# A change to a kernel

A Trainium2 kernel in raw Bass for eight cores. Each change is traced through the code before it is run; then its result is given, and at the end why.

## The inputs

From the reference program:

~~~python
kernel_name = 'mk_seq_postln_d1_jaxref_4096_555321'
def setup_inputs(seed: int = 0):
    np.random.seed(seed)
    _w = jnp.asarray
    def _L0_attn_setup():
        import jax, jax.numpy as jnp
        import numpy as np
        BLOCK_H = 32
        BLOCK_W = 32
        N_FEAT = 4096
        K_FEAT = 4096
        key = jax.random.key(seed)
        k1, k2, k3 = jax.random.split(key, 3)
        data = jax.random.normal(k1, (4, 1024, K_FEAT), dtype=jnp.float32)
        weight = jax.random.normal(k2, (N_FEAT, K_FEAT), dtype=jnp.float32) * 0.02
        nb, kb = (N_FEAT // BLOCK_H, K_FEAT // BLOCK_W)
        block_pattern = jax.random.randint(k3, (nb, kb), 0, 2, dtype=jnp.int32)
        mask = jnp.repeat(jnp.repeat(block_pattern, BLOCK_H, axis=0), BLOCK_W, axis=1)
        return {'data': data, 'weight': weight, 'mask': mask}
    _L0_attn_in = _L0_attn_setup()
    def _L0_ffn_setup():
        import jax, jax.numpy as jnp
        import numpy as np
        OUT, IN = (4096, 4096)
        PACKED = (OUT * IN + 1) // 2
        def _dequant_weight(weight_packed, scale, zero_point):
            low = (weight_packed & 15).astype(jnp.float32)
            high = (weight_packed >> 4 & 15).astype(jnp.float32)
            unpacked = jnp.stack([low, high], axis=1).reshape(-1)
            w = unpacked[:OUT * IN].reshape(OUT, IN)
            return (w - zero_point) * scale
        key = jax.random.key(seed)
        k1, k2, k3, k4, k5 = jax.random.split(key, 5)
        x = jax.random.normal(k1, (4, 2048, IN), dtype=jnp.float32)
        weight_packed = jax.random.randint(k2, (PACKED,), 0, 256, dtype=jnp.int32)
        scale = jax.random.uniform(k3, (OUT, 1), dtype=jnp.float32) * 0.01 + 0.0001
        zero_point = jax.random.uniform(k4, (OUT, 1), dtype=jnp.float32) * 8.0
        bias = jax.random.normal(k5, (OUT,), dtype=jnp.float32) * 0.02
        return {'x': x, 'weight_packed': weight_packed, 'scale': scale, 'zero_point': zero_point, 'bias': bias}
    _L0_ffn_in = _L0_ffn_setup()
    _d = {
        "L0_attn_data": _L0_attn_in["data"],
        "L0_attn_weight": _L0_attn_in["weight"],
        "L0_attn_mask": _L0_attn_in["mask"],
        "L0_ffn_weight_packed": _L0_ffn_in["weight_packed"],
        "L0_ffn_scale": _L0_ffn_in["scale"],
        "L0_ffn_zero_point": _L0_ffn_in["zero_point"],
        "L0_ffn_bias": _L0_ffn_in["bias"],
    }
    _x0 = _d["L0_attn_data"]
    _d["L0_attn_data"] = jax.random.normal(jax.random.fold_in(jax.random.key(seed), 1), (2, 4096, 4096), dtype=_x0.dtype)
    del _x0
    return _d
~~~

## The kernel

This version passes the check below.

~~~python
import numpy as np
from contextlib import ExitStack
import concourse.bass as bass
import concourse.mybir as mybir
from concourse.bass_utils import run_bass_kernel_spmd
F32 = mybir.dt.float32
BF16 = mybir.dt.bfloat16
I32 = mybir.dt.int32
AF = mybir.ActivationFunctionType
ALU = mybir.AluOpType
AX = mybir.AxisListType
N_CORES = 8
KAPPA = 0.5 ** 0.5
def build_program(D, SC):
    assert D == 4096 and SC == 1024
    C = 32
    HW = 512
    NV0 = 1
    NCG = 8
    NCH = 8
    nc = bass.Bass("TRN2", target_bir_lowering=False,
                   dynamic_dma_scratch_size=1024)
    t_xk = nc.dram_tensor("xk", [NCG, 128, 4 * SC], F32, kind="ExternalInput")
    t_w0 = nc.dram_tensor("w0", [NCG, 128, 512 * NV0], F32, kind="ExternalInput")
    t_w1 = nc.dram_tensor("w1", [C - NV0, 2, 128, 2048], F32, kind="ExternalInput")
    t_mk = nc.dram_tensor("mk", [C, 2, 128, 2048], I32, kind="ExternalInput")
    t_pk = nc.dram_tensor("pk", [NCH, 8, 64, 2048], I32, kind="ExternalInput")
    t_szb = nc.dram_tensor("szb", [NCH, 3 * HW], F32, kind="ExternalInput")
    t_sh = nc.dram_tensor("sh", [128, 1], I32, kind="ExternalInput")
    t_out = nc.dram_tensor("out", [SC, D], F32, kind="ExternalOutput")
    with ExitStack() as st_:
        E = st_.enter_context
        xbuf = E(nc.sbuf_tensor("xbuf", [128, 2 * C * HW], BF16))
        hbuf = E(nc.sbuf_tensor("hbuf", [128, 2 * C * HW], BF16))
        ring = E(nc.sbuf_tensor("ring", [128, 20480], F32))
        acc = E(nc.sbuf_tensor("acc", [128, 3072], F32))
        ones = E(nc.sbuf_tensor("ones", [128, 128], F32))
        invd = E(nc.sbuf_tensor("invd", [128, 1], F32))
        one1 = E(nc.sbuf_tensor("one1", [128, 1], F32))
        epsk = E(nc.sbuf_tensor("epsk", [128, 1], F32))
        bmr = E(nc.sbuf_tensor("bmr", [128, 2 * 2 * C], F32))
        bm = E(nc.sbuf_tensor("bm", [128, 4 * C], F32))
        shs = E(nc.sbuf_tensor("shs", [128, 1], I32))
        epsc = E(nc.sbuf_tensor("epsc", [128, 1], F32))
        mv1 = E(nc.sbuf_tensor("mv1", [128, 16], F32))
        nv1 = E(nc.sbuf_tensor("nv1", [128, 8], F32))
        rr1 = E(nc.sbuf_tensor("rr1", [128, 8], F32))
        esum = E(nc.sbuf_tensor("esum", [128, 8], F32))
        st2 = E(nc.sbuf_tensor("st2", [128, 128], F32))
        red2 = E(nc.sbuf_tensor("red2", [128, 16], F32))
        mv2 = E(nc.sbuf_tensor("mv2", [128, 16], F32))
        nv2 = E(nc.sbuf_tensor("nv2", [128, 8], F32))
        rr2 = E(nc.sbuf_tensor("rr2", [128, 8], F32))
        nm2 = E(nc.sbuf_tensor("nm2", [128, 8], F32))
        ring_bf = ring.bitcast(BF16)
        ring_i = ring.bitcast(I32)
        hst = hbuf.bitcast(F32)
        x_i = xbuf.bitcast(I32)
        x_f = xbuf.bitcast(F32)
        h_i = hbuf.bitcast(I32)
        ps = [E(nc.psum_tensor("ps%d" % i, [128, HW], F32)) for i in range(8)]
        RB_WM, RB_WR, RB_MR = 0, 32768, 57344
        def f32_at(byte, n):
            return ring[:, byte // 4: byte // 4 + n]
        def i32_at(byte, n):
            return ring_i[:, byte // 4: byte // 4 + n]
        def bf_at(byte, n):
            return ring_bf[:, byte // 2: byte // 2 + n]
        def wm_w(v, c):
            o = 4096 * (v % 4) + 128 * c
            return ring_bf[:, o: o + 128]
        def xt(h, c):
            o = C * HW * h + HW * c
            return xbuf[:, o: o + HW]
        def ht(h, v):
            o = C * HW * h + HW * v
            return hbuf[:, o: o + HW]
        def slab(v):
            return bf_at(RB_WR + 1024 * v, HW) if v < 24 else bf_at(1024 * (v - 24), HW)
        def slab4(k):
            return bf_at(RB_WR + 4096 * k, 4 * HW) if k < 6 else bf_at(4096 * (k - 6), 4 * HW)
        def hct(j, n):
            o = D * j + HW * n
            return xbuf[:, o: o + HW]
        def tmp(t):
            return f32_at(8192 + 2048 * t, HW)
        def fout(j, half):
            b = 16384 if j % 2 == 0 else RB_MR
            return f32_at(b + 8192 * half, 2048)
        def bcrow(n, r):
            o = 1536 * (n % 2) + HW * r
            return acc[:, o: o + HW]
        def acc_s(h):
            return acc[:, HW * h: HW * (h + 1)]
        def acc_q(h):
            return acc[:, SC + HW * h: SC + HW * (h + 1)]
        def acc_e(h):
            o = (4 * D * h + 3072) // 2
            return x_f[:, o: o + HW]
        def sqb(i):
            return acc[:, 2 * SC + HW * (i % 2): 2 * SC + HW * (i % 2 + 1)]
        def junk(t):
            return bf_at(8192 + 2048 * t, HW)
        mbs = tmp(3)
        def idx(v, h):
            if v < C - 4:
                return 2 * v + h
            return 2 * (C - 4) + 4 * h + (v - (C - 4))
        vh = sorted(((v, h) for v in range(C) for h in range(2)), key=lambda a: idx(*a))
        def bank1(v, h):
            return (2 * v + h) % 8
        BANK2 = (2, 4, 6, 1, 5, 7, 0, 3)
        def sem(name):
            return E(nc.semaphore(name))
        q_sh = sem("q_shift")
        q_x = [sem("q_x%d" % i) for i in range(4)]
        q_m = [sem("q_mask%d" % i) for i in range(3)]
        q_w = [sem("q_w%d" % i) for i in range(3)]
        q_pk = [sem("q_packed%d" % i) for i in range(3)]
        q_bc = [sem("q_rows%d" % i) for i in range(2)]
        q_tr = [sem("q_transposed%d" % i) for i in range(NCH)]
        q_out = [sem("q_out%d" % i) for i in range(4)]
        s_cst = sem("s_constants")
        s_az = sem("s_acc_zeroed")
        s_red = sem("s_mask_reduced")
        s_bm = sem("s_block_mask")
        s_xc = sem("s_x_cast")
        s_rt = sem("s_x_regrouped")
        s_wf = sem("s_w_masked")
        s_g1 = sem("s_gemm1")
        s_ev = sem("s_h_evicted")
        s_sq = sem("s_h_squared")
        s_as = sem("s_acc_sum")
        s_aq = sem("s_acc_squares")
        s_mb = sem("s_mean_bcast")
        s_mc = sem("s_mean_copied")
        s_st = sem("s_stats_columns")
        s_sc = sem("s_stats_scaled")
        s_nv = sem("s_negvar1")
        s_ln = sem("s_logvar1")
        s_r = sem("s_rstd1")
        s_cen = sem("s_h_centered")
        s_ea = sem("s_acc_centered")
        s_em = sem("s_centered_cols")
        s_es = sem("s_centered_sum")
        s_zs = sem("s_zero_scaled")
        s_un = sem("s_unpacked")
        s_cast = sem("s_slab_cast")
        s_slab = sem("s_slab_free")
        s_g2 = sem("s_gemm2")
        s_a, s_b, s_c, s_x2 = sem("s_epi_scale"), sem("s_epi_zero"), sem("s_epi_res"), sem("s_epi_x2")
        s_q2 = sem("s_squares2")
        s_red2, s_mv2, s_nv2 = sem("s_sums2"), sem("s_means2"), sem("s_negvar2")
        s_ln2, s_r2, s_nm2 = sem("s_logvar2"), sem("s_rstd2"), sem("s_shift2")
        s_fa, s_fv = sem("s_final_scalar"), sem("s_final_vector")
        blk = E(nc.Block())
        @blk.sync
        def _(e):
            def load_mask(i):
                if i >= 3:
                    e.wait_ge(s_red, i - 2)
                e.dma_start(out=i32_at(RB_MR + 8192 * (i % 3), 2048),
                            in_=t_mk.ap()[i // 2, i % 2]).then_inc(q_m[i % 3], 16)
            def load_x(g):
                if g >= 4:
                    e.wait_ge(s_xc, g - 3)
                e.dma_start(out=hst[:, 4096 * (g % 4): 4096 * (g % 4 + 1)],
                            in_=t_xk.ap()[g]).then_inc(q_x[g % 4], 16)
            def load_w0(g):
                if g >= 3:
                    e.wait_ge(s_wf, g - 2)
                e.dma_start(out=f32_at(RB_WR + 8192 * (g % 3), 512 * NV0),
                            in_=t_w0.ap()[g]).then_inc(q_w[g % 3], 16)
            def load_w(v, j):
                i = NCG + 2 * (v - NV0) + j
                e.wait_ge(s_wf, i - 2)
                e.dma_start(out=f32_at(RB_WR + 8192 * (i % 3), 2048),
                            in_=t_w1.ap()[v - NV0, j]).then_inc(q_w[i % 3], 16)
            def load_rows(n):
                if n < 2:
                    e.wait_ge(s_st, 2)
                    e.wait_ge(s_mb, 2)
                    e.wait_ge(s_aq, 2 * C)
                else:
                    e.wait_ge(s_x2, 8 * (n - 1))
                e.dma_start(out=acc[:, 1536 * (n % 2): 1536 * (n % 2 + 1)],
                            in_=bass.AP(t_szb, 1536 * n, [[0, 128], [1, 1536]])
                            ).then_inc(q_bc[n % 2], 16)
            def transpose_h(n):
                for h in range(2):
                    e.wait_ge(s_g1, 60 + 4 * h)
                    if n >= 6:
                        e.wait_ge(s_em, h + 1)
                    for v in range(4 * n, 4 * n + 4):
                        e.wait_ge(s_cen, C * h + v + 1)
                        dst = bass.AP(xbuf, 4 * D * h + 128 * v,
                                      [[2 * C * HW, 128], [D, 4], [1, 128]])
                        e.dma_start_transpose(out=dst, in_=ht(h, v)).then_inc(q_tr[n], 16)
            e.dma_start(out=shs[:], in_=t_sh.ap()).then_inc(q_sh, 16)
            for i in range(2 * NV0):
                load_mask(i)
            for g in range(NCG):
                load_x(g)
                load_w0(g)
            for v in range(NV0, C):
                load_mask(2 * v)
                load_mask(2 * v + 1)
                load_w(v, 0)
                load_w(v, 1)
            transpose_h(0)
            load_rows(0)
            load_rows(1)
            transpose_h(1)
            for n in range(2, NCH):
                load_rows(n)
                transpose_h(n)
            for j in range(8):
                for half in range(2):
                    if j < 7:
                        e.wait_ge(s_fa, 2 * j + half + 1)
                    elif half == 0:
                        e.wait_ge(s_fv, 1)
                    else:
                        e.wait_ge(s_fa, 15)
                    e.dma_start(out=t_out.ap()[128 * j: 128 * (j + 1),
                                               2048 * half: 2048 * (half + 1)],
                                in_=fout(j, half)).then_inc(q_out[2 * (j % 2) + half], 16)
            for i in range(4):
                e.wait_ge(q_out[i], 64)
        @blk.gpsimd
        def _(e):
            e.memset(acc[:, 0: 2 * SC], 0.0).then_inc(s_az, 1)
            e.wait_ge(s_az, 1)
            def add_stats(i):
                v, h = vh[i]
                e.wait_ge(s_ev, i + 1)
                if v > 0:
                    e.wait_ge(s_as, idx(v - 1, h) + 1)
                e.tensor_tensor(acc_s(h), acc_s(h), ht(h, v), ALU.add).then_inc(s_as, 1)
                e.wait_ge(s_sq, i + 1)
                if v > 0:
                    e.wait_ge(s_aq, idx(v - 1, h) + 1)
                e.tensor_tensor(acc_q(h), acc_q(h), sqb(i), ALU.add).then_inc(s_aq, 1)
            def add_centered(h, v):
                e.wait_ge(s_cen, C * h + v + 1)
                if v == 1:
                    e.wait_ge(s_g1, 60 + 4 * h)
                    e.tensor_tensor(acc_e(h), ht(h, 0), ht(h, 1), ALU.add).then_inc(s_ea, 1)
                else:
                    e.wait_ge(s_ea, (C - 1) * h + v - 1)
                    e.tensor_tensor(acc_e(h), acc_e(h), ht(h, v), ALU.add).then_inc(s_ea, 1)
            def scale_zero(n):
                e.wait_ge(q_bc[n % 2], 16 * (n // 2 + 1))
                e.tensor_tensor(bcrow(n, 1), bcrow(n, 1), bcrow(n, 0), ALU.mult).then_inc(s_zs, 1)
            for i in range(2 * C - 4):
                add_stats(i)
            for t in range(4):
                add_stats(2 * C - 4 + t)
                for v in range(5 * t + 1, 5 * t + 6):
                    add_centered(0, v)
            for v in range(21, C):
                add_centered(0, v)
            scale_zero(0)
            for v in range(1, C):
                add_centered(1, v)
            for n in range(1, NCH):
                scale_zero(n)
        @blk.vector
        def _(e):
            def reduce_mask(i):
                e.wait_ge(q_m[i % 3], 16 * (i // 3 + 1))
                src = i32_at(RB_MR + 8192 * (i % 3), 2048).rearrange("p (b n) -> p b n", b=2)
                e.tensor_reduce(bmr[:, 2 * i: 2 * i + 2], src, AX.X, ALU.add).then_inc(s_red, 1)
                e.wait_ge(s_red, i + 1)
                e.tensor_scalar(bm[:, 2 * i: 2 * i + 2], bmr[:, 2 * i: 2 * i + 2],
                                0.0, None, ALU.is_gt).then_inc(s_bm, 1)
            def cast_x(g):
                e.wait_ge(q_x[g % 4], 16 * (g // 4 + 1))
                dst = bass.AP(xbuf, 4 * g * HW,
                              [[2 * C * HW, 128], [HW, 4], [C * HW, 2], [1, HW]])
                src = hst[:, 4096 * (g % 4): 4096 * (g % 4 + 1)].rearrange(
                    "p (c h s) -> p c h s", h=2, s=HW)
                e.tensor_copy(dst, src).then_inc(s_xc, 1)
            def regroup_x(h, q):
                e.wait_ge(s_xc, NCG)
                o = C * HW // 2 * h + 64 * q
                pat = [[C * HW, 128], [1, 64], [HW // 2, C]]
                e.transpose(bass.AP(h_i, o, pat), bass.AP(x_i, o, pat)).then_inc(s_rt, 1)
            def evict(i):
                v, h = vh[i]
                e.wait_ge(s_g1, i + 1)
                e.wait_ge(s_rt, 4 * h + 4)
                e.tensor_tensor(ht(h, v), ps[bank1(v, h)][:, 0:HW], ht(h, v),
                                ALU.add).then_inc(s_ev, 1)
            def unpack(n, k):
                i = 8 * n + k
                e.wait_ge(q_pk[i % 3], 16 * (i // 3 + 1))
                t = i32_at(RB_MR + 8192 * (i % 3), 2048)
                e.tensor_scalar(t, t, shs[:, 0:1], 15, ALU.logical_shift_right,
                                ALU.bitwise_and).then_inc(s_un, 1)
            def center(h, v):
                if h == 0:
                    e.wait_ge(s_mb, 1)
                    m = ps[0][:, 0:HW]
                else:
                    e.wait_ge(s_mc, 1)
                    m = mbs
                if v == 0:
                    e.wait_ge(s_as, 60 + 4 * h)
                    e.wait_ge(s_sq, 60 + 4 * h)
                e.scalar_tensor_tensor(ht(h, v), ht(h, v), KAPPA, m, ALU.mult,
                                       ALU.subtract).then_inc(s_cen, 1)
            def stats1(h):
                b = ps[2] if h == 0 else ps[5]
                e.wait_ge(s_st, h + 1)
                e.tensor_copy(mv1[:, 8 * h: 8 * h + 8], b[:, 0:8]).then_inc(s_sc, 1)
                e.wait_ge(s_sc, 3 * h + 1)
                e.tensor_tensor(nv1[:, 4 * h: 4 * h + 4], mv1[:, 8 * h: 8 * h + 4],
                                mv1[:, 8 * h: 8 * h + 4], ALU.mult).then_inc(s_sc, 1)
                e.wait_ge(s_sc, 3 * h + 2)
                e.tensor_tensor(nv1[:, 4 * h: 4 * h + 4], nv1[:, 4 * h: 4 * h + 4],
                                mv1[:, 8 * h + 4: 8 * h + 8], ALU.subtract).then_inc(s_sc, 1)
            def centered_sum(h):
                e.wait_ge(s_em, h + 1)
                b = ps[BANK2[4 * h]]
                e.tensor_copy(esum[:, 4 * h: 4 * h + 4], b[:, 0:4]).then_inc(s_es, 1)
            def epi_a(n, j, t):
                i = 8 * n + j
                e.wait_ge(s_g2, i + 1)
                e.wait_ge(q_bc[n % 2], 16 * (n // 2 + 1))
                if i < 4:
                    e.wait_ge(s_cen, 2 * C)
                else:
                    e.wait_ge(s_x2, i - 3)
                    e.wait_ge(s_q2, i - 3)
                e.tensor_tensor(tmp(t), ps[BANK2[j]][:, 0:HW], bcrow(n, 0),
                                ALU.mult).then_inc(s_a, 1)
            def epi_b(n, j, t):
                e.wait_ge(s_a, 8 * n + j + 1)
                e.wait_ge(s_es, j // 4 + 1)
                e.wait_ge(s_zs, n + 1)
                e.scalar_tensor_tensor(tmp(t), bcrow(n, 1), esum[:, j: j + 1], tmp(t),
                                       ALU.mult, ALU.subtract, reverse1=True).then_inc(s_b, 1)
            def epi_c(n, j, t):
                e.wait_ge(s_b, 8 * n + j + 1)
                e.wait_ge(q_tr[n], 128)
                e.tensor_tensor(tmp(t), tmp(t), hct(j, n), ALU.add).then_inc(s_c, 1)
            def epi_x2(n, j, t):
                e.wait_ge(s_c, 8 * n + j + 1)
                e.wait_ge(s_r, j // 4 + 1)
                e.scalar_tensor_tensor(hct(j, n), tmp(t), rr1[:, j: j + 1], bcrow(n, 2),
                                       ALU.mult, ALU.add,
                                       accum_out=st2[:, 16 * j + n: 16 * j + n + 1]
                                       ).then_inc(s_x2, 1)
            def stats2(j):
                e.wait_ge(s_q2, 8 * 7 + j + 1)
                e.wait_ge(s_x2, 8 * 7 + j + 1)
                e.tensor_reduce(red2[:, 2 * j: 2 * j + 2],
                                st2[:, 16 * j: 16 * j + 16].rearrange("p (k n) -> p k n", k=2),
                                AX.X, ALU.add).then_inc(s_red2, 1)
                e.wait_ge(s_red2, j + 1)
                e.tensor_scalar(mv2[:, 2 * j: 2 * j + 2], red2[:, 2 * j: 2 * j + 2],
                                1.0 / D, None, ALU.mult).then_inc(s_mv2, 1)
                e.wait_ge(s_mv2, j + 1)
                e.scalar_tensor_tensor(nv2[:, j: j + 1], mv2[:, 2 * j: 2 * j + 1],
                                       mv2[:, 2 * j: 2 * j + 1], mv2[:, 2 * j + 1: 2 * j + 2],
                                       ALU.mult, ALU.subtract).then_inc(s_nv2, 1)
            def shift2(j):
                e.wait_ge(s_r2, j + 1)
                e.tensor_scalar(nm2[:, j: j + 1], mv2[:, 2 * j: 2 * j + 1], rr2[:, j: j + 1],
                                -1.0, ALU.mult, ALU.mult).then_inc(s_nm2, 1)
            e.memset(ones[:], KAPPA / D).then_inc(s_cst, 1)
            e.memset(invd[:], 1.0 / D).then_inc(s_cst, 1)
            e.memset(one1[:], 1.0).then_inc(s_cst, 1)
            e.memset(epsk[:], 1e-5 * KAPPA * KAPPA).then_inc(s_cst, 1)
            e.memset(epsc[:], 1e-5).then_inc(s_cst, 1)
            for i in range(2 * NV0):
                reduce_mask(i)
            for g in range(NCG):
                cast_x(g)
            regroup_x(0, 0)
            reduce_mask(2)
            reduce_mask(3)
            regroup_x(0, 1)
            regroup_x(0, 2)
            reduce_mask(4)
            reduce_mask(5)
            regroup_x(0, 3)
            regroup_x(1, 0)
            reduce_mask(6)
            reduce_mask(7)
            evict(0)
            regroup_x(1, 1)
            reduce_mask(8)
            reduce_mask(9)
            regroup_x(1, 2)
            regroup_x(1, 3)
            evict(1)
            reduce_mask(10)
            reduce_mask(11)
            evict(2)
            evict(3)
            evict(4)
            evict(5)
            for u in range(1, C - 4):
                if u > 2:
                    evict(2 * u)
                if u + 5 < C:
                    reduce_mask(2 * (u + 5))
                if u > 2:
                    evict(2 * u + 1)
                if u + 5 < C:
                    reduce_mask(2 * (u + 5) + 1)
            e.wait_ge(q_sh, 16)
            evict(56)
            evict(57)
            unpack(0, 0)
            evict(58)
            unpack(0, 1)
            unpack(0, 2)
            evict(59)
            unpack(0, 3)
            unpack(0, 4)
            unpack(0, 5)
            evict(60)
            for v in range(9):
                center(0, v)
            evict(61)
            unpack(0, 6)
            unpack(0, 7)
            for v in range(9, 18):
                center(0, v)
            evict(62)
            stats1(0)
            for v in range(18, 27):
                center(0, v)
            evict(63)
            for v in range(27, C):
                center(0, v)
            stats1(1)
            for v in range(C):
                center(1, v)
            for n in range(NCH - 1):
                if n > 0:
                    for t in range(4):
                        epi_a(n - 1, 4 + t, t)
                unpack(n + 1, 0)
                unpack(n + 1, 1)
                unpack(n + 1, 2)
                if n == 1:
                    centered_sum(1)
                if n > 0:
                    for t in range(4):
                        epi_b(n - 1, 4 + t, t)
                    for t in range(4):
                        epi_c(n - 1, 4 + t, t)
                    for t in range(4):
                        epi_x2(n - 1, 4 + t, t)
                for t in range(4):
                    epi_a(n, t, t)
                unpack(n + 1, 3)
                if n == 0:
                    centered_sum(0)
                for t in range(4):
                    epi_b(n, t, t)
                unpack(n + 1, 4)
                for t in range(4):
                    epi_c(n, t, t)
                unpack(n + 1, 5)
                for t in range(4):
                    epi_x2(n, t, t)
                unpack(n + 1, 6)
                unpack(n + 1, 7)
            for t in range(4):
                epi_a(NCH - 2, 4 + t, t)
            for t in range(4):
                epi_b(NCH - 2, 4 + t, t)
            for t in range(4):
                epi_c(NCH - 2, 4 + t, t)
            for t in range(4):
                epi_x2(NCH - 2, 4 + t, t)
            n = NCH - 1
            for j in range(8):
                epi_a(n, j, j % 4)
                epi_b(n, j, j % 4)
                epi_c(n, j, j % 4)
                epi_x2(n, j, j % 4)
                stats2(j)
                shift2(j)
            e.wait_ge(s_nm2, 8)
            e.wait_ge(q_out[2], 48)
            e.tensor_scalar(fout(7, 0), xbuf[:, 7 * D: 7 * D + 2048], rr2[:, 7:8], nm2[:, 7:8],
                            ALU.mult, ALU.add).then_inc(s_fv, 1)
        @blk.scalar
        def _(e):
            def mask_w0(cg):
                e.wait_ge(q_w[cg % 3], 16 * (cg // 3 + 1))
                e.wait_ge(s_bm, 2 * NV0)
                for v in range(NV0):
                    for b in range(4):
                        src = f32_at(RB_WR + 8192 * (cg % 3) + 512 * (4 * v + b), 128
                                     ).rearrange("p (c n) -> p c n", n=32)
                        dst = bass.AP(ring_bf, 4096 * v + 512 * cg + 32 * b,
                                      [[40960, 128], [128, 4], [1, 32]])
                        i = e.mul(dst, src, bm[:, 4 * v + b: 4 * v + b + 1])
                i.then_inc(s_wf, 1)
            def mask_w(v):
                if v >= 4:
                    e.wait_ge(s_g1, 2 * (v - 4) + 2)
                e.wait_ge(s_bm, 2 * v + 2)
                for j in range(2):
                    w = NCG + 2 * (v - NV0) + j
                    e.wait_ge(q_w[w % 3], 16 * (w // 3 + 1))
                    for b in range(4):
                        src = f32_at(RB_WR + 8192 * (w % 3) + 2048 * b, 512
                                     ).rearrange("p (c n) -> p c n", n=32)
                        dst = bass.AP(ring_bf, 4096 * (v % 4) + 2048 * j + 32 * b,
                                      [[40960, 128], [128, 16], [1, 32]])
                        i = e.mul(dst, src, bm[:, 4 * v + b: 4 * v + b + 1])
                    i.then_inc(s_wf, 1)
            def square(i):
                v, h = vh[i]
                e.wait_ge(s_ev, i + 1)
                if i >= 2:
                    e.wait_ge(s_aq, i - 1)
                e.activation(sqb(i), ht(h, v), AF.Square).then_inc(s_sq, 1)
            def load_packed(i):
                if i < 3:
                    e.wait_ge(s_red, 2 * C)
                else:
                    e.wait_ge(s_cast, i - 2)
                e.dma_start(out=i32_at(RB_MR + 8192 * (i % 3), 2048),
                            in_=bass.AP(t_pk, i * 64 * 2048,
                                        [[2048, 64], [0, 2], [1, 2048]])
                            ).then_inc(q_pk[i % 3], 16)
            def cast(n, k):
                i = 8 * n + k
                e.wait_ge(s_un, i + 1)
                if n == 0:
                    e.wait_ge(s_wf, NCG + 2 * (C - NV0))
                    if k >= 6:
                        e.wait_ge(s_g1, 61)
                elif k < 7:
                    e.wait_ge(s_slab, 7 * (n - 1) + k + 1)
                else:
                    e.wait_ge(s_g2, 8 * n)
                e.copy(slab4(k), i32_at(RB_MR + 8192 * (i % 3), 2048)).then_inc(s_cast, 1)
                if i + 3 < 8 * NCH:
                    load_packed(i + 3)
            def rstd1(h):
                e.wait_ge(s_sc, 3 * h + 3)
                e.activation(nv1[:, 4 * h: 4 * h + 4], nv1[:, 4 * h: 4 * h + 4], AF.Ln,
                             bias=epsk[:], scale=-KAPPA * KAPPA).then_inc(s_ln, 1)
                e.wait_ge(s_ln, h + 1)
                e.activation(rr1[:, 4 * h: 4 * h + 4], nv1[:, 4 * h: 4 * h + 4], AF.Exp,
                             scale=-0.5).then_inc(s_r, 1)
            def square2(n, j):
                e.wait_ge(s_x2, 8 * n + j + 1)
                e.activation(junk(j % 4), hct(j, n), AF.Square,
                             accum_out=st2[:, 16 * j + 8 + n: 16 * j + 9 + n]).then_inc(s_q2, 1)
            e.wait_ge(s_cst, 5)
            for cg in range(NCG):
                mask_w0(cg)
            for v in range(NV0, 5):
                mask_w(v)
            for u in range(C - 5):
                square(2 * u)
                square(2 * u + 1)
                if u + 5 < C:
                    mask_w(u + 5)
            for i in range(3):
                load_packed(i)
            square(54)
            square(55)
            square(56)
            square(57)
            cast(0, 0)
            square(58)
            cast(0, 1)
            cast(0, 2)
            square(59)
            for k in range(3, 6):
                cast(0, k)
            square(60)
            square(61)
            cast(0, 6)
            cast(0, 7)
            square(62)
            rstd1(0)
            square(63)
            e.wait_ge(s_mb, 2)
            e.copy(mbs, ps[3][:, 0:HW]).then_inc(s_mc, 1)
            rstd1(1)
            for n in range(NCH - 1):
                if n > 0:
                    for t in range(4):
                        square2(n - 1, 4 + t)
                for k in range(6):
                    cast(n + 1, k)
                for t in range(4):
                    square2(n, t)
                cast(n + 1, 6)
                cast(n + 1, 7)
            for t in range(4):
                square2(NCH - 2, 4 + t)
            for j in range(8):
                square2(NCH - 1, j)
                e.wait_ge(s_nv2, j + 1)
                e.activation(nv2[:, j: j + 1], nv2[:, j: j + 1], AF.Ln,
                             bias=epsc[:], scale=-1.0).then_inc(s_ln2, 1)
                e.wait_ge(s_ln2, j + 1)
                e.activation(rr2[:, j: j + 1], nv2[:, j: j + 1], AF.Exp,
                             scale=-0.5).then_inc(s_r2, 1)
                e.wait_ge(s_nm2, j + 1)
                for half in range(2):
                    if j == 7 and half == 0:
                        continue
                    if j == 1:
                        e.wait_ge(s_cast, 64)
                    if j >= 2:
                        e.wait_ge(q_out[2 * (j % 2) + half], 16 * (j // 2))
                    o = D * j + 2048 * half
                    e.activation(fout(j, half), xbuf[:, o: o + 2048], AF.Identity,
                                 bias=nm2[:, j: j + 1], scale=rr2[:, j: j + 1]).then_inc(s_fa, 1)
        @blk.tensor
        def _(e):
            def g1(v, c, h):
                i = e.matmul(ps[bank1(v, h)][:, 0:HW], wm_w(v, c), xt(h, c),
                             start=(c == 0), stop=(c == C - 1), skip_group_check=True)
                if c == C - 1:
                    i.then_inc(s_g1, 1)
            def run1(v, h):
                if v >= 4:
                    e.wait_ge(s_ev, idx(v - 4, h) + 1)
                for c in range(C):
                    if h == 0 and c % 16 == 0:
                        e.wait_ge(s_wf, NCG + 2 * (v - NV0) + c // 16 + 1)
                    g1(v, c, h)
            def mean_bcast(h):
                e.wait_ge(s_as, 60 + 4 * h)
                e.matmul(ps[3 * h][:, 0:HW], ones[:], acc_s(h), start=True, stop=True,
                         skip_group_check=True).then_inc(s_mb, 1)
            def stat_cols(h):
                b = ps[2] if h == 0 else ps[5]
                e.wait_ge(s_aq, 60 + 4 * h)
                for k in range(2):
                    for j in range(4):
                        o = SC * k + HW * h + 128 * j
                        i = e.matmul(b[:, 4 * k + j: 4 * k + j + 1], acc[:, o: o + 128],
                                     invd[:, 0:1], start=True, stop=True,
                                     skip_group_check=True)
                i.then_inc(s_st, 1)
            def sum_cols(h):
                b = ps[BANK2[4 * h]]
                e.wait_ge(s_ea, (C - 1) * (h + 1))
                e.wait_ge(s_a, 4 * h + 1)
                for j in range(4):
                    i = e.matmul(b[:, j: j + 1], acc_e(h)[:, 128 * j: 128 * (j + 1)],
                                 one1[:], start=True, stop=True, skip_group_check=True)
                i.then_inc(s_em, 1)
            def g2(n, j, v):
                h = j // 4
                o = C * HW * h + HW * v + 128 * (j % 4)
                i = e.matmul(ps[BANK2[j]][:, 0:HW], hbuf[:, o: o + 128], slab(v),
                             start=(v == 0), stop=(v == C - 1), skip_group_check=True)
                if v == C - 1:
                    i.then_inc(s_g2, 1)
                return i
            e.wait_ge(s_cst, 5)
            for cg in range(NCG):
                e.wait_ge(s_xc, cg + 1)
                e.wait_ge(s_wf, cg + 1)
                if cg < NCG - 1:
                    for c in range(4 * cg, 4 * cg + 4):
                        for v in range(NV0):
                            for h in range(2):
                                g1(v, c, h)
                else:
                    for v in range(NV0):
                        for h in range(2):
                            for c in range(4 * cg, 4 * cg + 4):
                                g1(v, c, h)
            for i in range(2 * NV0, 61):
                run1(*vh[i])
            mean_bcast(0)
            run1(*vh[61])
            stat_cols(0)
            run1(*vh[62])
            run1(*vh[63])
            for n in range(NCH - 1):
                for g in range(2):
                    for v in range(C):
                        if g == 0 and v % 4 == 0:
                            e.wait_ge(s_cast, 8 * n + v // 4 + 1)
                        if n == 0:
                            e.wait_ge(s_cen, C * g + v + 1)
                        for t in range(4):
                            j = 4 * g + t
                            if v == 0:
                                if n > 0:
                                    e.wait_ge(s_a, 8 * (n - 1) + j + 1)
                                    if n == 1 and t == 0:
                                        e.wait_ge(s_es, g + 1)
                                elif g == 0:
                                    e.wait_ge(s_sc, 1)
                                    e.wait_ge(s_ev, 61)
                                else:
                                    e.wait_ge(s_sc, 4)
                                    e.wait_ge(s_ev, 64)
                                    e.wait_ge(s_mc, 1)
                            i = g2(n, j, v)
                        if g == 1 and v % 4 == 3 and v < C - 1:
                            i.then_inc(s_slab, 1)
                        if n == 0 and g == 0 and v == 5:
                            mean_bcast(1)
                        if n == 0 and g == 0 and v == 9:
                            stat_cols(1)
                        if n == 0 and g == 1 and v == 8:
                            sum_cols(0)
                        if n == 1 and g == 0 and v == 16:
                            sum_cols(1)
            n = NCH - 1
            for j in range(8):
                e.wait_ge(s_a, 8 * (n - 1) + j + 1)
                for v in range(C):
                    if j == 0 and v % 4 == 0:
                        e.wait_ge(s_cast, 8 * n + v // 4 + 1)
                    g2(n, j, v)
    return nc
def host_prepare(D, SC, x, W, mask, packed, scale, zp, bias, n_cores):
    C = 32
    p = np.arange(128)
    kbp = 4 * (p % 32) + p // 32
    w5 = W.reshape(32, 4, 32, 128, 32)[:, :, :, kbp, :]
    w0 = np.ascontiguousarray(
        w5[0:1].reshape(1, 4, 32, 128, 8, 4).transpose(4, 3, 0, 1, 5, 2)).reshape(8, 128, 512)
    w1 = np.ascontiguousarray(
        w5[1:].reshape(31, 4, 32, 128, 2, 16).transpose(0, 4, 3, 1, 5, 2)).reshape(31, 2, 128, 2048)
    m5 = mask.astype(np.int32, copy=False).reshape(32, 2, 2, 32, 128, 32)[:, :, :, :, kbp, :]
    mk = np.ascontiguousarray(m5.transpose(0, 1, 4, 2, 5, 3)).reshape(32, 2, 128, 2048)
    pk = np.ascontiguousarray(
        packed.reshape(8, 512, 8, 4, 64).transpose(0, 2, 4, 3, 1)).reshape(8, 8, 64, 2048)
    szb = np.ascontiguousarray(
        np.stack([scale.reshape(8, 512), zp.reshape(8, 512), bias.reshape(8, 512)], axis=1)
    ).reshape(8, 1536).astype(np.float32, copy=False)
    sh = np.ascontiguousarray(((np.arange(128) % 2) * 4).astype(np.int32).reshape(128, 1))
    shared = dict(w0=w0, w1=w1, mk=mk, pk=pk, szb=szb, sh=sh)
    in_maps = []
    for cix in range(n_cores):
        xT = x[SC * cix: SC * (cix + 1)].T
        m = dict(shared)
        m["xk"] = np.ascontiguousarray(
            xT.reshape(128, 8, 4, SC)[kbp].transpose(1, 0, 2, 3)).reshape(8, 128, 4 * SC)
        in_maps.append(m)
    return in_maps
def kernel(L0_attn_data, L0_attn_weight, L0_attn_mask, L0_ffn_weight_packed,
           L0_ffn_scale, L0_ffn_zero_point, L0_ffn_bias):
    D = L0_attn_weight.shape[0]
    B, S, _ = L0_attn_data.shape
    SC = B * S // N_CORES
    x = np.ascontiguousarray(np.asarray(L0_attn_data, dtype=np.float32).reshape(B * S, D))
    in_maps = host_prepare(
        D, SC, x, np.asarray(L0_attn_weight, np.float32),
        np.asarray(L0_attn_mask), np.asarray(L0_ffn_weight_packed, np.int32),
        np.asarray(L0_ffn_scale, np.float32), np.asarray(L0_ffn_zero_point, np.float32),
        np.asarray(L0_ffn_bias, np.float32), N_CORES)
    nc = build_program(D, SC)
    res = run_bass_kernel_spmd(nc, in_maps, core_ids=list(range(N_CORES)))
    out = np.concatenate([np.asarray(res.results[c]["out"]) for c in range(N_CORES)], axis=0)
    return out.reshape(B, S, D)
~~~

## The check

Each version is built for the chip and then run in the instruction-level simulator with its race detector on. The run must end, and the outputs must be finite and agree with the reference within bounds. A version can fail by a data race, a semaphore race, a deadlock, NaN or inf, wrong values, a read of memory that it has not written, or a refusal by the build. The simulator fills memory that was never written with NaN and refuses most reads of bytes that still belong to an earlier tile. The race detector takes semaphore waits and drains, with what follows from them, as order. Queue order serves between TensorE's matmuls and transposes, except in the row-tile case below; on another engine it does not order a compute instruction's write after an earlier compute instruction's read, whatever the distance. It also counts as data races, when nothing orders them, two engines on one PSUM bank and 32-partition quadrant, reads included; two matmuls from different row tiles of one tiling mode into one bank and quadrant; and two Pool instructions in which different Q7 cores both read or both write the same 16 partitions, the cores being counted from each operand's start partition. A wait on an engine's compute instruction covers its earlier compute instructions. Most reads of SBUF or PSUM bytes last written under another tensor's name are refused, padding included.

## Change 1, to the kernel above

~~~diff
--- before.py
+++ after.py
@@ -82,6 +82,15 @@
         def hct(j, n):
             o = D * j + HW * n
             return xbuf[:, o: o + HW]
+        def x2_cols(j, c0, cn):
+            return xbuf[:, D * j + c0: D * j + c0 + cn]
+        def h_tok(h, v, j):
+            o = C * HW * h + HW * v + 128 * j
+            return hbuf[:, o: o + 128]
+        def acc_tok(o, j):
+            return acc[:, o + 128 * j: o + 128 * (j + 1)]
+        def stg_at(k):
+            return 24576 // 2 + 2048 * (k % 2)
         def tmp(t):
             return f32_at(8192 + 2048 * t, HW)
         def fout(j, half):
@@ -97,11 +106,12 @@
         def acc_e(h):
             o = (4 * D * h + 3072) // 2
             return x_f[:, o: o + HW]
+        def acc_e_tok(h, j):
+            return acc_e(h)[:, 128 * j: 128 * (j + 1)]
         def sqb(i):
             return acc[:, 2 * SC + HW * (i % 2): 2 * SC + HW * (i % 2 + 1)]
         def junk(t):
             return bf_at(8192 + 2048 * t, HW)
-        mbs = tmp(3)
         def idx(v, h):
             if v < C - 4:
                 return 2 * v + h
@@ -118,7 +128,7 @@
         q_w = [sem("q_w%d" % i) for i in range(3)]
         q_pk = [sem("q_packed%d" % i) for i in range(3)]
         q_bc = [sem("q_rows%d" % i) for i in range(2)]
-        q_tr = [sem("q_transposed%d" % i) for i in range(NCH)]
+        q_tr = [sem("q_token_order%d" % i) for i in range(2 * NCH)]
         q_out = [sem("q_out%d" % i) for i in range(4)]
         s_cst = sem("s_constants")
         s_az = sem("s_acc_zeroed")
@@ -133,7 +143,6 @@
         s_as = sem("s_acc_sum")
         s_aq = sem("s_acc_squares")
         s_mb = sem("s_mean_bcast")
-        s_mc = sem("s_mean_copied")
         s_st = sem("s_stats_columns")
         s_sc = sem("s_stats_scaled")
         s_nv = sem("s_negvar1")
@@ -144,6 +153,7 @@
         s_em = sem("s_centered_cols")
         s_es = sem("s_centered_sum")
         s_zs = sem("s_zero_scaled")
+        s_tp = sem("s_h_blocks_turned")
         s_un = sem("s_unpacked")
         s_cast = sem("s_slab_cast")
         s_slab = sem("s_slab_free")
@@ -186,16 +196,20 @@
                 e.dma_start(out=acc[:, 1536 * (n % 2): 1536 * (n % 2 + 1)],
                             in_=bass.AP(t_szb, 1536 * n, [[0, 128], [1, 1536]])
                             ).then_inc(q_bc[n % 2], 16)
-            def transpose_h(n):
-                for h in range(2):
-                    e.wait_ge(s_g1, 60 + 4 * h)
-                    if n >= 6:
-                        e.wait_ge(s_em, h + 1)
-                    for v in range(4 * n, 4 * n + 4):
-                        e.wait_ge(s_cen, C * h + v + 1)
-                        dst = bass.AP(xbuf, 4 * D * h + 128 * v,
-                                      [[2 * C * HW, 128], [D, 4], [1, 128]])
-                        e.dma_start_transpose(out=dst, in_=ht(h, v)).then_inc(q_tr[n], 16)
+            def move_h(n, h):
+                k = 2 * n + h
+                e.wait_ge(s_tp, k + 1)
+                if n >= 6:
+                    e.wait_ge(s_em, h + 1)
+                o = stg_at(k)
+                for a in range(4):
+                    for b in range(4):
+                        e.dma_start(
+                            out=xbuf[32 * b: 32 * b + 32, 4 * D * h: 4 * D * (h + 1)].rearrange(
+                                "p (u n a w) -> p u n a w", u=4, n=NCH, a=4)[:, :, n, a, :],
+                            in_=ring_bf[32 * a: 32 * a + 32, o: o + 2048].rearrange(
+                                "p (u b w) -> p u b w", u=4, b=4)[:, :, b, :]
+                            ).then_inc(q_tr[k], 16)
             e.dma_start(out=shs[:], in_=t_sh.ap()).then_inc(q_sh, 16)
             for i in range(2 * NV0):
                 load_mask(i)
@@ -207,13 +221,15 @@
                 load_mask(2 * v + 1)
                 load_w(v, 0)
                 load_w(v, 1)
-            transpose_h(0)
             load_rows(0)
             load_rows(1)
-            transpose_h(1)
-            for n in range(2, NCH):
-                load_rows(n)
-                transpose_h(n)
+            move_h(0, 0)
+            move_h(0, 1)
+            for n in range(1, NCH):
+                move_h(n, 0)
+                if n >= 2:
+                    load_rows(n)
+                move_h(n, 1)
             for j in range(8):
                 for half in range(2):
                     if j < 7:
@@ -254,12 +270,11 @@
                 e.tensor_tensor(bcrow(n, 1), bcrow(n, 1), bcrow(n, 0), ALU.mult).then_inc(s_zs, 1)
             for i in range(2 * C - 4):
                 add_stats(i)
+            cuts = (1, 6, 11, 12, C)
             for t in range(4):
                 add_stats(2 * C - 4 + t)
-                for v in range(5 * t + 1, 5 * t + 6):
+                for v in range(cuts[t], cuts[t + 1]):
                     add_centered(0, v)
-            for v in range(21, C):
-                add_centered(0, v)
             scale_zero(0)
             for v in range(1, C):
                 add_centered(1, v)
@@ -299,17 +314,24 @@
                 e.tensor_scalar(t, t, shs[:, 0:1], 15, ALU.logical_shift_right,
                                 ALU.bitwise_and).then_inc(s_un, 1)
             def center(h, v):
-                if h == 0:
-                    e.wait_ge(s_mb, 1)
-                    m = ps[0][:, 0:HW]
-                else:
-                    e.wait_ge(s_mc, 1)
-                    m = mbs
+                e.wait_ge(s_mb, h + 1)
+                m = ps[3 * h][:, 0:HW]
                 if v == 0:
                     e.wait_ge(s_as, 60 + 4 * h)
                     e.wait_ge(s_sq, 60 + 4 * h)
                 e.scalar_tensor_tensor(ht(h, v), ht(h, v), KAPPA, m, ALU.mult,
                                        ALU.subtract).then_inc(s_cen, 1)
+            def turn_h(n, h):
+                k = 2 * n + h
+                e.wait_ge(s_cen, C * h + 4 * n + 4)
+                if k < 2:
+                    e.wait_ge(s_g1, 2 * C)
+                else:
+                    e.wait_ge(q_tr[k - 2], 256)
+                e.transpose(bass.AP(ring_bf, stg_at(k), [[40960, 128], [32, 4], [128, 16], [1, 32]]),
+                            bass.AP(hbuf, C * HW * h + HW * 4 * n,
+                                    [[2 * C * HW, 128], [512, 4], [32, 16], [1, 32]])
+                            ).then_inc(s_tp, 1)
             def stats1(h):
                 b = ps[2] if h == 0 else ps[5]
                 e.wait_ge(s_st, h + 1)
@@ -343,7 +365,7 @@
                                        ALU.mult, ALU.subtract, reverse1=True).then_inc(s_b, 1)
             def epi_c(n, j, t):
                 e.wait_ge(s_b, 8 * n + j + 1)
-                e.wait_ge(q_tr[n], 128)
+                e.wait_ge(q_tr[2 * n + j // 4], 256)
                 e.tensor_tensor(tmp(t), tmp(t), hct(j, n), ALU.add).then_inc(s_c, 1)
             def epi_x2(n, j, t):
                 e.wait_ge(s_c, 8 * n + j + 1)
@@ -438,8 +460,10 @@
             for v in range(27, C):
                 center(0, v)
             stats1(1)
+            turn_h(0, 0)
             for v in range(C):
                 center(1, v)
+            turn_h(0, 1)
             for n in range(NCH - 1):
                 if n > 0:
                     for t in range(4):
@@ -456,6 +480,7 @@
                         epi_c(n - 1, 4 + t, t)
                     for t in range(4):
                         epi_x2(n - 1, 4 + t, t)
+                    turn_h(n, 1)
                 for t in range(4):
                     epi_a(n, t, t)
                 unpack(n + 1, 3)
@@ -471,6 +496,7 @@
                     epi_x2(n, t, t)
                 unpack(n + 1, 6)
                 unpack(n + 1, 7)
+                turn_h(n + 1, 0)
             for t in range(4):
                 epi_a(NCH - 2, 4 + t, t)
             for t in range(4):
@@ -480,6 +506,7 @@
             for t in range(4):
                 epi_x2(NCH - 2, 4 + t, t)
             n = NCH - 1
+            turn_h(n, 1)
             for j in range(8):
                 epi_a(n, j, j % 4)
                 epi_b(n, j, j % 4)
@@ -489,7 +516,7 @@
                 shift2(j)
             e.wait_ge(s_nm2, 8)
             e.wait_ge(q_out[2], 48)
-            e.tensor_scalar(fout(7, 0), xbuf[:, 7 * D: 7 * D + 2048], rr2[:, 7:8], nm2[:, 7:8],
+            e.tensor_scalar(fout(7, 0), x2_cols(7, 0, 2048), rr2[:, 7:8], nm2[:, 7:8],
                             ALU.mult, ALU.add).then_inc(s_fv, 1)
         @blk.scalar
         def _(e):
@@ -588,8 +615,6 @@
             square(62)
             rstd1(0)
             square(63)
-            e.wait_ge(s_mb, 2)
-            e.copy(mbs, ps[3][:, 0:HW]).then_inc(s_mc, 1)
             rstd1(1)
             for n in range(NCH - 1):
                 if n > 0:
@@ -619,8 +644,7 @@
                         e.wait_ge(s_cast, 64)
                     if j >= 2:
                         e.wait_ge(q_out[2 * (j % 2) + half], 16 * (j // 2))
-                    o = D * j + 2048 * half
-                    e.activation(fout(j, half), xbuf[:, o: o + 2048], AF.Identity,
+                    e.activation(fout(j, half), x2_cols(j, 2048 * half, 2048), AF.Identity,
                                  bias=nm2[:, j: j + 1], scale=rr2[:, j: j + 1]).then_inc(s_fa, 1)
         @blk.tensor
         def _(e):
@@ -645,8 +669,8 @@
                 e.wait_ge(s_aq, 60 + 4 * h)
                 for k in range(2):
                     for j in range(4):
-                        o = SC * k + HW * h + 128 * j
-                        i = e.matmul(b[:, 4 * k + j: 4 * k + j + 1], acc[:, o: o + 128],
+                        i = e.matmul(b[:, 4 * k + j: 4 * k + j + 1],
+                                     acc_tok(SC * k + HW * h, j),
                                      invd[:, 0:1], start=True, stop=True,
                                      skip_group_check=True)
                 i.then_inc(s_st, 1)
@@ -655,13 +679,12 @@
                 e.wait_ge(s_ea, (C - 1) * (h + 1))
                 e.wait_ge(s_a, 4 * h + 1)
                 for j in range(4):
-                    i = e.matmul(b[:, j: j + 1], acc_e(h)[:, 128 * j: 128 * (j + 1)],
+                    i = e.matmul(b[:, j: j + 1], acc_e_tok(h, j),
                                  one1[:], start=True, stop=True, skip_group_check=True)
                 i.then_inc(s_em, 1)
             def g2(n, j, v):
                 h = j // 4
-                o = C * HW * h + HW * v + 128 * (j % 4)
-                i = e.matmul(ps[BANK2[j]][:, 0:HW], hbuf[:, o: o + 128], slab(v),
+                i = e.matmul(ps[BANK2[j]][:, 0:HW], h_tok(h, v, j % 4), slab(v),
                              start=(v == 0), stop=(v == C - 1), skip_group_check=True)
                 if v == C - 1:
                     i.then_inc(s_g2, 1)
@@ -707,7 +730,8 @@
                                 else:
                                     e.wait_ge(s_sc, 4)
                                     e.wait_ge(s_ev, 64)
-                                    e.wait_ge(s_mc, 1)
+                                    if t == 3:
+                                        e.wait_ge(s_cen, 2 * C)
                             i = g2(n, j, v)
                         if g == 1 and v % 4 == 3 and v < C - 1:
                             i.then_inc(s_slab, 1)
@@ -717,7 +741,7 @@
                             stat_cols(1)
                         if n == 0 and g == 1 and v == 8:
                             sum_cols(0)
-                        if n == 1 and g == 0 and v == 16:
+                        if n == 1 and g == 0 and v == 22:
                             sum_cols(1)
             n = NCH - 1
             for j in range(8):
@@ -739,9 +763,10 @@
     m5 = mask.astype(np.int32, copy=False).reshape(32, 2, 2, 32, 128, 32)[:, :, :, :, kbp, :]
     mk = np.ascontiguousarray(m5.transpose(0, 1, 4, 2, 5, 3)).reshape(32, 2, 128, 2048)
     pk = np.ascontiguousarray(
-        packed.reshape(8, 512, 8, 4, 64).transpose(0, 2, 4, 3, 1)).reshape(8, 8, 64, 2048)
+        packed.reshape(8, 4, 4, 32, 8, 4, 64).transpose(0, 4, 6, 5, 2, 1, 3)
+    ).reshape(8, 8, 64, 2048)
     szb = np.ascontiguousarray(
-        np.stack([scale.reshape(8, 512), zp.reshape(8, 512), bias.reshape(8, 512)], axis=1)
+        np.stack([scale.reshape(-1), zp.reshape(-1), bias.reshape(-1)]).reshape(3, 8, 4, 4, 32).transpose(1, 0, 3, 2, 4)
     ).reshape(8, 1536).astype(np.float32, copy=False)
     sh = np.ascontiguousarray(((np.arange(128) % 2) * 4).astype(np.int32).reshape(128, 1))
     shared = dict(w0=w0, w1=w1, mk=mk, pk=pk, szb=szb, sh=sh)
@@ -767,4 +792,5 @@
     nc = build_program(D, SC)
     res = run_bass_kernel_spmd(nc, in_maps, core_ids=list(range(N_CORES)))
     out = np.concatenate([np.asarray(res.results[c]["out"]) for c in range(N_CORES)], axis=0)
-    return out.reshape(B, S, D)
+    out = out.reshape(B * S, 8, 4, 4, 32).transpose(0, 1, 3, 2, 4)
+    return np.ascontiguousarray(out).reshape(B, S, D)
~~~

### Trace

1. The diff, hunk by hunk.
- New views `x2_cols`, `h_tok`, `acc_tok`, `acc_e_tok` name old slices. `stg_at(k)` names two new staging slots in `ring`.
- `mbs` and `s_mc` go. `q_tr` grows to 16 semaphores and `s_tp` is added.
- Sync: `move_h(n, h)`, 16 plain DMAs each, replaces `transpose_h`. `load_rows(n)` now sits between the two moves for n >= 2.
- Pool: `cuts` reorders `add_centered(0, v)`.
- Vector: `center(1, v)` reads `ps[3]`; `turn_h` is added; `epi_c` waits on `q_tr[2 * n + j // 4]` at 256.
- Scalar: the copy of the mean goes; the final read uses `x2_cols`.
- Tensor: at n=0, g=1, t=3 a wait `s_cen >= 2 * C` replaces the one on `s_mc`; `sum_cols(1)` moves from v=16 to v=22.
- Host: columns of `pk`, `szb` and the output are permuted.

2. Values: does the feature order agree? `turn_h` reads block (v', blk) at 512v'+32blk and writes it at 32v'+128blk. With blk = 4u+b, staging partition 32a+p, column 512u+128b+32v'+w holds token 128u+32b+p and feature 512n+128v'+32a+w. `move_h` puts it at partition 32b+p, row j=4h+u, column 512n+128a+32v'+w. The order within 512 is thus (a, v', w). The host turns `packed` from (n, v', a, w) into (..., a, v', w), does the same for scale, zero point and bias, and the final `transpose(0, 1, 3, 2, 4)` inverts it. The values agree.

3. DMA shapes. The destination slice has 16384 columns = 4*8*4*w, so w=128, giving [32, 4, 128]. The source has 2048 = 4*4*128, giving [32, 4, 128]. Partitions come from dim 0 on both sides. Sixteen DMAs at 16 each reach exactly 256, and only the full count is waited on. The Vector transpose is SBUF to SBUF in 32x32 blocks of bf16, with matching counts 4, 16 and 32.

4. The removed mean copy. `center(1, v)` reads `ps[3]` after `s_mb >= 2`. That bank is `BANK2[7]`, first overwritten by `g2` at j=7, t=3. `e.wait_ge(s_cen, 2 * C)` stands there, and all 32 reads of half 1 come before it. `mean_bcast(1)` itself waits for `s_as >= 64`, which follows all evictions, including that of bank 3. The centering needs no g=1 matmul, so no cycle forms; `mean_bcast(1)` is issued in g=0 after v=5.

5. Could the new queue order deadlock? Vector posts `s_tp` in the order (0,0), (0,1), (1,0), (1,1), (2,0), (2,1), which is the order Sync consumes. `turn_h(0, 0)` waits for `s_g1 >= 64`, and the last GEMM1 runs precede the second GEMM. `load_rows(2)` needs `s_x2 >= 8`, posted before `turn_h(1, 1)`, and sits behind `move_h(2, 0)`, whose turn ends Vector's n=1 trip. Trip n=2 can therefore get its rows. At the last trip `load_rows(7)` needs `s_x2 >= 48`; those are done in Vector's n=6 trip, before `turn_h(7, 0)`.

6. Pool and `sum_cols(1)`. Pool's cuts are 1..5, 6..10, 11, and 12..31. Values 6..10 need `center(0, 10)`, which Vector reaches after `evict(61)` and two unpacks; the casts those need wait for nothing from Pool's later work. Value 11 also lies in Vector's 9..17 group. The last cut follows `add_stats(63)`, and `evict(63)` does not depend on it. `sum_cols(1)` at v=22 needs `s_cast >= 14`; `unpack(1, 5)` is in Vector's n=0 trip, before it waits in `centered_sum(1)`. The bank was read by `epi_a(0, 4)`, guarded by `s_a >= 5`. No cycle appears.

7. Staging bytes. `stg_at(k)` starts at bf16 element 12288 or 14336, so the slots are bytes 24576..28671 (even k) and 28672..32767 (odd k). Earlier owner: masked-weight slot 3, bytes 24576..32767, read last by GEMM1 and closed by `e.wait_ge(s_g1, 2 * C)` for k=0 and 1. Slabs 24..31 hold bytes 0..8191 and `tmp` holds 8192..16383: disjoint. Reuse at k waits `q_tr[k - 2]` at 256, so the moves out of the slot have finished.

8. Later owner: who else writes these bytes? `fout(j, half)` for even j starts at 16384, and half 1 covers 24576..32767. It overlaps both slots entirely. The first such write is Scalar's `activation(fout(0, 1), ...)` at j=0. Its last conditions are `s_nv2 >= 1`, `s_r2` (its own) and `s_nm2 >= 1`; the `q_out` wait starts at j=2 and the `s_cast` wait only at j=1.

9. Are the last moves' reads finished by then? For k=14, `epi_c(7, 0)` waits `q_tr[14] >= 256`; `shift2(0)` follows through `s_c`, `s_x2` and `s_nv2`, so even-slot reads are ordered. For k=15, the odd slot, `turn_h(7, 1)` writes bytes 28672..32767 before the j loop, and `move_h(7, 1)` on Sync then reads them by DMA. The only wait on `q_tr[15]` is in `epi_c(7, j)` with j//4 = 1, first at j=4. Scalar's write of `fout(0, 1)` comes at j=0, and `fout(2, 1)` at j=2.

10. Does anything else cover those 16 reads? `epi_a(7, 0)` waits `q_bc[1] >= 64`, but `load_rows(7)` is issued before `move_h(7, 1)`. `epi_b` waits `s_zs >= 8`, which depends on the same rows DMA. Tensor's last trip waits on `s_a` and `s_cast` alone. The output DMA of `fout(0, 1)` stands after the moves on Sync, but it follows Scalar's write instead of preceding it, and the Trainium skill's DMA page says completion is not FIFO per issuing engine. `s_tp >= 16` orders only Vector's turn before the move. No chain leads from the move's completion to Scalar at j=0.

11. In the earlier version these bytes were free after GEMM1, so `fout(0, 1)` needed no such wait. Now a DMA read of partitions 0..127, bytes 28672..32767, and a ScalarE write of the same bytes are unordered. Even if the DMAs usually finish during an epilogue, the detector takes only waits, drains and what follows from them as order.

12. Weighing: values, shapes, banks and waits for progress close. One fault remains, unordered on every schedule: `move_h(7, 1)` reading the odd staging slot against the write of `fout(0, 1)`. The forecast is a data race in `ring`.

Verdict before the run: it fails with a data race (chance of passing: 7 in 100).

### Result

The version failed with a data race.

~~~text
RaceCondition: Single-core race (core 0)
WRITE(ring) without proper synchronization with prior op READ(ring) that updates q_token_order15 to 16, but this WRITE only waited on q_token_order15 >= 0. The prior op is SDMA packets on HWDGE queue of SP (qSPDynamicHW) engines 0,1,2,3,4,5,6,7,8,9,10,11,12,13,14,15 (#391 on engine 0).
Prior Instruction I-601 :  SP DMACopy out=[dt.bfloat16@xbuf_set+19968:[[32768, 32], [4096, 4], [1, 128]]] in=[dt.bfloat16@ring_set+14336:[[40960, 32], [512, 4], [1, 128]]] queue=qSPDynamicHW mode=Copy oob_is_err=True cce_op=AluOpType.bypass single_packet=False ant_dge_precooked=False  update:S[q_token_order15]+=16
Current Instruction I-4142 : ACT Activation out=[dt.float32@ring_set+6144:[[20480, 128], [1, 2048]]] in=[dt.bfloat16@xbuf_set+2048:[[32768, 128], [1, 2048]], dt.float32@nm2_set:[[8, 128], [1, 1]], dt.float32@rr2_set:[[8, 128], [1, 1]], 0] func=ActivationFunctionType.Identity  update:S[s_final_scalar]++1
~~~

## Trying a fix

Steps 9 to 11 found this fault. The message's READ, `xbuf_set+19968` from `ring_set+14336`, is the first DMA of `move_h(7, 1)` on `q_token_order15`; its WRITE at `ring_set+6144` is `fout(0, 1)`, byte 24576. Scalar needs the full 256 before that write.

~~~diff
--- before.py
+++ after.py
@@ -641,4 +641,6 @@
                     if j == 7 and half == 0:
                         continue
+                    if j == 0 and half == 1:
+                        e.wait_ge(q_tr[15], 256)
                     if j == 1:
                         e.wait_ge(s_cast, 64)
~~~

All 16 DMAs of the last move add 16 each, so 256 proves every read of the odd slot done before `fout(0, 1)`. The even slot is ordered through `epi_c(7, 0)` and `s_nm2`. The move needs `s_tp >= 16`, posted before Vector's last loop, and `s_em >= 2`; nothing in it waits for Scalar's final writes, so no cycle forms. `fout(2, 1)` follows on Scalar. The remaining risk is a second race or a value fault that the stop concealed. Chance of passing: 90 in 100.

The patched version passed the check.

The pass confirms that the added wait supplies the missing order and that the check finds no second fault behind the race; the patched version was not run on a chip. It cures the fault without extra order. It gives up the overlap of Scalar's `fout(0, 1)` write with the last moves. The same wait in Vector's `shift2(0)`, before `s_nm2` is posted, would also do, but would hold `fout(0, 0)` too.

## Why change 1 failed

The deciding rule is the check's: between a DMA and an engine only waits, drains and what follows from them count as order, and issuing a DMA early proves nothing about its end. Before the change no DMA read these bytes before `fout(0, 1)` was written; the first to read them was the output DMA, which waits for that write.

On a chip nothing prevents the overwrite before the reads. The epilogue of j=0 and its statistics usually intervene, so corruption is possible but probably rare; not run.

The trace in hindsight. The forecast was right, by the right cause. The overlap of `fout(0, 1)` with the slots, found in step 8, and the absence of a wait on `q_tr[15]` before j = 4, found in steps 9 and 10, decided it.

Step 8 is wrong in listing `s_r2` among the conditions of Scalar's write: Scalar itself waits there on `s_ln2`, and `s_r2` is awaited in Vector's `shift2`, behind `s_nm2`. That does not touch the race.

The doubts about values and deadlock are settled by the patched version's pass, since it adds only one wait.

To carry over. When a change stages data in bytes that a later output buffer reuses, check that every DMA reading a staging slot has completed, by waits, drains and what follows from them, before an engine's first write over its bytes. A wait that only a later consumer of the moved data makes does not order that write.
